# A change to a kernel

A Trainium2 kernel in raw Bass. Each change is traced through the code before it is run; then its result is given, and at the end why.

## The inputs

From the reference program:

~~~python
kernel_name = 'mk_dlrm_tower_d1_rec_r8_6b107f'
~~~

The reference program's inputs, by name, type and shape:

~~~text
r_dense_features: float32 [512, 128]
ids: int32 [512, 26]
tbl_0: float32 [125000, 128]
tbl_1: float32 [12500, 128]
tbl_2: float32 [1000, 128]
tbl_3: float32 [12500, 128]
tbl_4: float32 [1000, 128]
tbl_5: float32 [1250, 128]
tbl_6: float32 [1000, 128]
tbl_7: float32 [12500, 128]
tbl_8: float32 [1250, 128]
tbl_9: float32 [1250, 128]
tbl_10: float32 [12500, 128]
tbl_11: float32 [1250, 128]
tbl_12: float32 [1250, 128]
tbl_13: float32 [1000, 128]
tbl_14: float32 [1000, 128]
tbl_15: float32 [1250, 128]
tbl_16: float32 [1250, 128]
tbl_17: float32 [1000, 128]
tbl_18: float32 [1000, 128]
tbl_19: float32 [12500, 128]
tbl_20: float32 [1250, 128]
tbl_21: float32 [12500, 128]
tbl_22: float32 [12500, 128]
tbl_23: float32 [1000, 128]
tbl_24: float32 [1000, 128]
tbl_25: float32 [1250, 128]
W_top1: float32 [607, 512]
b_top1: float32 [512]
W_top2: float32 [512, 256]
b_top2: float32 [256]
W_top3: float32 [256, 1]
~~~

## The kernel

This version passes the check below.

~~~python
from contextlib import ExitStack
import numpy as np
import concourse.bass as bass
from concourse import mybir
F32 = mybir.dt.float32
F32R = mybir.dt.float32r
I32 = mybir.dt.int32
ALU = mybir.AluOpType
ACT = mybir.ActivationFunctionType
P = 128
BATCH, DIM, FIELDS = 512, 128, 26
TILES = BATCH // P
SLOTS = FIELDS + 1
HALF = (SLOTS - 1) // 2
H1, H2 = 512, 256
ONEHOT = [2, 4, 6, 13, 14, 17, 18, 23]
GATHERED = [f for f in range(FIELDS) if f not in ONEHOT]
NOH = len(ONEHOT)
FIXED = 1 + NOH
OH_ROWS = 1000
OH_PART = 125
OH_CH = OH_ROWS // OH_PART
DVE_CH = [OH_CH - 1 - j % 2 for j in range(NOH)]
GROUP = [4, 3, 3, 3, 3, 2]
GROUPS = len(GROUP)
GROUP_AT = [sum(GROUP[:i]) for i in range(GROUPS + 1)]
assert GROUP_AT[-1] == len(GATHERED) and GROUPS % 2 == 0 and GROUPS == NOH - 2 and SLOTS % 2 == 1
NEAR = SLOTS - HALF
ZCH = 3
ZF = SLOTS // ZCH
ZK = ZF * HALF
ETS = SLOTS + 1
BLK = 32
QUADS = P // BLK
NT1, NT2 = H1 // P, H2 // P
def slot_fields():
    return [0] + [1 + f for f in ONEHOT] + [1 + f for f in GATHERED]
def w1_pair_rows():
    of = slot_fields()
    rows = []
    for f in range(SLOTS):
        for step in range(1, HALF + 1):
            a, b = sorted((of[f], of[(f + step) % SLOTS]))
            if a == 0:
                rows.append(DIM + b - 1)
            else:
                i, j = a - 1, b - 1
                rows.append(DIM + FIELDS + i * FIELDS - i * (i + 1) // 2 + j - i - 1)
    return rows
def dlrm_tower(nc, ids, ids_oh, dense_t, oh_tables, tables, w1_pairs, w1_dense, w2, w3, b1, b2, ident, rows, out):
    ctx = ExitStack()
    with ctx:
        def sb(name, shape, dt=F32):
            return ctx.enter_context(nc.sbuf_tensor(name, shape, dt))
        def psum(name, shape):
            return ctx.enter_context(nc.psum_tensor(name, shape, F32))
        def sem(name):
            return ctx.enter_context(nc.semaphore(name))
        ids_sb = sb("ids_sb", [P, TILES * FIELDS], I32)
        ids_bc = sb("ids_bc", [OH_PART, NOH, BATCH], I32)
        ident_sb = sb("ident_sb", [P, P])
        rows_sb = sb("rows_sb", [OH_PART, 2 * OH_CH + 1])
        raw = sb("raw", [OH_PART, 2, OH_CH * DIM])
        hi = sb("hi", [OH_PART, 2, OH_CH, DIM], F32R)
        lo = sb("lo", [OH_PART, 2, OH_CH, DIM], F32R)
        onehot = sb("onehot", [OH_PART, 2, OH_CH, BATCH], F32R)
        dist = sb("dist", [OH_PART, BATCH])
        fixed = sb("fixed", [P, FIXED, BATCH])
        got = sb("got", [P, len(GATHERED), DIM])
        vecs = sb("vecs", [P, P, ETS])
        zfull = sb("zfull", [P, SLOTS + HALF, BLK])
        pairs = sb("pairs", [P, SLOTS, HALF])
        zt = sb("zt", [ZK, ZCH, P])
        w1p_sb = sb("w1p_sb", [ZK, ZCH, H1])
        w1d_sb = sb("w1d_sb", [P, 2, H1])
        w1s_sb = sb("w1s_sb", [P, H1])
        w2_sb = sb("w2_sb", [P, NT1, H2])
        w3_sb = sb("w3_sb", [P, NT2])
        b1_sb = sb("b1_sb", [P, NT1])
        b2_sb = sb("b2_sb", [P, NT2])
        h1 = sb("h1", [P, NT1, P])
        h2 = sb("h2", [P, NT2, BATCH])
        y_sb = sb("y_sb", [P, TILES])
        turn_ps = [psum(f"turn_ps{i}", [P, 512]) for i in range(2)]
        gram_ps = psum("gram_ps", [P, BLK, BLK])
        zt_ps = psum("zt_ps", [P, 512])
        h1_ps = [psum(f"h1_ps{i}", [P, 512]) for i in range(2)]
        h2_ps = psum("h2_ps", [P, 512])
        h2_at = [h2_ps[:, 0:P], h1_ps[0][:, 0:P]]
        y_ps = zt_ps[:, ZCH * P:ZCH * P + TILES]
        ids_in = sem("ids_in")
        rows_in = sem("rows_in")
        bc_in = [sem(f"bc_in{j}") for j in range(NOH)]
        table_in = [sem(f"table_in{i}") for i in range(2)]
        ident_in = sem("ident_in")
        dense_in = sem("dense_in")
        weights_in = sem("weights_in")
        gathered = [sem(f"gathered{i}") for i in range(GROUPS)]
        hi_ready = sem("hi_ready")
        lo_ready = sem("lo_ready")
        oh_dve = sem("oh_dve")
        dist_ready = sem("dist_ready")
        oh_act = sem("oh_act")
        looked_up = sem("looked_up")
        fixed_ready = sem("fixed_ready")
        turned = sem("turned")
        vecs_fixed = sem("vecs_fixed")
        vecs_moved = sem("vecs_moved")
        gram_cleared = sem("gram_cleared")
        gram_done = sem("gram_done")
        z_ready = sem("z_ready")
        near_ready = sem("near_ready")
        pairs_ready = sem("pairs_ready")
        zt_done = sem("zt_done")
        zt_ready = sem("zt_ready")
        w1_summed = sem("w1_summed")
        h1_done = sem("h1_done")
        h1a_ready = sem("h1a_ready")
        h1b_ready = sem("h1b_ready")
        h2_done = sem("h2_done")
        h2_ready = sem("h2_ready")
        h2_far_ready = sem("h2_far_ready")
        y_done = sem("y_done")
        y_ready = sem("y_ready")
        out_done = sem("out_done")
        def walk(f0, f1):
            z = zfull[:]
            return bass.AP(z.tensor, z.offset + BLK + (BLK + 1) * f0, [z.ap[0], [BLK + 1, f1 - f0], [BLK, HALF]])
        block = ctx.enter_context(nc.Block())
        @block.sync
        def _(sp):
            sp.dma_start(ids_sb[:], ids).then_inc(ids_in, 16)
            for j in range(NOH):
                if j >= 2:
                    sp.wait_ge(lo_ready, j - 1)
                sp.dma_start(ids_bc[:, j, :], ids_oh[j:j + 1, :].to_broadcast([OH_PART, BATCH])).then_inc(bc_in[j], 16)
                if j >= 1:
                    sp.dma_start(raw[:, j % 2, :], oh_tables[j]).then_inc(table_in[j % 2], 16)
                if j == 1:
                    sp.dma_start(ident_sb[:], ident).then_inc(ident_in, 16)
            sp.dma_start(fixed[:, 0, :], dense_t).then_inc(dense_in, 16)
            for there, here in ((w1p_sb, w1_pairs), (w1d_sb, w1_dense), (w2_sb, w2), (w3_sb, w3), (b1_sb, b1), (b2_sb, b2)):
                sp.dma_start(there[:], here).then_inc(weights_in, 16)
            sp.wait_ge(y_ready, 1)
            sp.dma_start(out, y_sb[:]).then_inc(out_done, 16)
            sp.wait_ge(out_done, 16)
        @block.gpsimd
        def _(pool):
            pool.wait_ge(ids_in, 16)
            for t in range(TILES):
                for i in range(GROUPS):
                    if t > 0:
                        pool.wait_ge(turned, GROUPS * (t - 1) + i + 1)
                    for k in range(GROUP_AT[i], GROUP_AT[i + 1]):
                        at = t * FIELDS + GATHERED[k]
                        nc.gpsimd.indirect_dma_start(
                            out=got[:, k, :], out_offset=None, in_=tables[k],
                            in_offset=bass.IndirectOffsetOnAxis(ap=ids_sb[:, at:at + 1], axis=0),
                        ).then_inc(gathered[i], 16)
        @block.scalar
        def _(act):
            act.dma_start(rows_sb[:], rows).then_inc(rows_in, 16)
            act.dma_start(raw[:, 0, :], oh_tables[0]).then_inc(table_in[0], 16)
            def look_up(j):
                if j < NOH:
                    act.wait_ge(table_in[j % 2], 16 * (j // 2 + 1))
                    if j >= 2:
                        act.wait_ge(looked_up, j - 1)
                    nc.scalar.activation(hi[:, j % 2].rearrange("p c d -> p (c d)"), raw[:, j % 2, :],
                                         ACT.Copy).then_inc(hi_ready, 1)
                    act.wait_ge(bc_in[j], 16)
                    act.wait_ge(rows_in, 16)
                    for c in range(DVE_CH[j], OH_CH):
                        n = sum(OH_CH - m for m in DVE_CH[:j]) + c - DVE_CH[j]
                        if n > 0:
                            act.wait_ge(oh_act, n)
                        nc.scalar.activation(dist[:], ids_bc[:, j, :], ACT.Square,
                                             bias=rows_sb[:, OH_CH + c:OH_CH + c + 1]).then_inc(dist_ready, 1)
                        act.wait_ge(dist_ready, n + 1)
                        nc.scalar.activation(onehot[:, j % 2, c, :], dist[:], ACT.Relu,
                                             bias=rows_sb[:, 2 * OH_CH:], scale=-1.0).then_inc(oh_act, 1)
                if j >= 1:
                    act.wait_ge(looked_up, j)
                    nc.scalar.activation(fixed[:, j, :], h1_ps[(j - 1) % 2][:, 0:BATCH],
                                         ACT.Copy).then_inc(fixed_ready, 1)
            def move_group(t, i):
                act.wait_ge(turned, GROUPS * t + i + 1)
                nc.scalar.activation(
                    vecs[:, :, FIXED + GROUP_AT[i]:FIXED + GROUP_AT[i + 1]].rearrange("d b s -> d s b"),
                    turn_ps[i % 2][:, 0:GROUP[i] * P].rearrange("d (s b) -> d s b", s=GROUP[i]),
                    ACT.Copy).then_inc(vecs_moved, 1)
            def move_fixed(t):
                nc.scalar.activation(vecs[:, :, 0:FIXED].rearrange("d b s -> d s b"),
                                     fixed[:, :, bass.ds(t * P, P)], ACT.Copy).then_inc(vecs_fixed, 1)
            def relu_h1a(t):
                act.wait_ge(h1_done, 2 * t + 1)
                if not (isinstance(t, int) and t == 0):
                    act.wait_ge(h2_done, NT2 * t)
                for n in range(NT1 // 2):
                    nc.scalar.activation(h1[:, n, :], h1_ps[0][:, n * P:(n + 1) * P], ACT.Relu,
                                         bias=b1_sb[:, n:n + 1]).then_inc(h1a_ready, 1)
            def relu_h2(t):
                act.wait_ge(h2_done, NT2 * t + 1)
                nc.scalar.activation(h2[:, 0, bass.ds(t * P, P)], h2_at[0], ACT.Relu, bias=b2_sb[:, 0:1]).then_inc(h2_ready, 1)
            def near_pairs(t):
                act.wait_ge(z_ready, 2 * t + 1)
                if not (isinstance(t, int) and t == 0):
                    act.wait_ge(zt_done, t)
                nc.scalar.activation(pairs[:, 0:NEAR, :], walk(0, NEAR), ACT.Copy).then_inc(near_ready, 1)
            for j in range(NOH):
                look_up(j)
                if j >= 2:
                    move_group(0, j - 2)
            act.wait_ge(fixed_ready, NOH - 1)
            act.wait_ge(dense_in, 16)
            nc.scalar.activation(vecs[:, :, 0:NOH].rearrange("d b s -> d s b"), fixed[:, 0:NOH, 0:P],
                                 ACT.Copy).then_inc(vecs_fixed, 1)
            act.wait_ge(looked_up, NOH)
            last_sum = h1_ps[(NOH - 1) % 2]
            nc.scalar.activation(vecs[:, :, NOH], last_sum[:, 0:P], ACT.Copy).then_inc(vecs_fixed, 1)
            nc.scalar.activation(fixed[:, NOH, :], last_sum[:, 0:BATCH], ACT.Copy).then_inc(fixed_ready, 1)
            act.wait_ge(weights_in, 6 * 16)
            with act.Fori(1, TILES) as t:
                act.wait_ge(gram_done, t)
                move_group(t, 0)
                move_group(t, 1)
                near_pairs(t - 1)
                act.wait_ge(fixed_ready, NOH)
                move_fixed(t)
                for i in range(2, GROUPS - 1):
                    move_group(t, i)
                relu_h1a(t - 1)
                move_group(t, GROUPS - 1)
                relu_h2(t - 1)
            near_pairs(TILES - 1)
            relu_h1a(TILES - 1)
            relu_h2(TILES - 1)
            act.wait_ge(y_done, 1)
            nc.scalar.activation(y_sb[:], y_ps, ACT.Copy).then_inc(y_ready, 1)
        @block.vector
        def _(dve):
            nc.vector.memset(gram_ps[:], 0.0).then_inc(gram_cleared, 1)
            for j in range(NOH):
                dve.wait_ge(bc_in[j], 16)
                dve.wait_ge(rows_in, 16)
                if j >= 2:
                    dve.wait_ge(looked_up, j - 1)
                for c in range(DVE_CH[j]):
                    nc.vector.tensor_scalar(onehot[:, j % 2, c, :], ids_bc[:, j, :], rows_sb[:, c:c + 1], None,
                                            ALU.is_equal).then_inc(oh_dve, 1)
                    if c == 3:
                        dve.wait_ge(hi_ready, j + 1)
                        nc.vector.tensor_tensor(lo[:, j % 2].rearrange("p c d -> p (c d)"), raw[:, j % 2, :],
                                                hi[:, j % 2].rearrange("p c d -> p (c d)"),
                                                ALU.subtract).then_inc(lo_ready, 1)
            dve.wait_ge(weights_in, 6 * 16)
            nc.vector.tensor_tensor(w1s_sb[:], w1d_sb[:, 0, :], w1d_sb[:, 1, :], ALU.add).then_inc(w1_summed, 1)
            def pair_products(t):
                later = not (isinstance(t, int) and t == 0)
                dve.wait_ge(gram_done, t + 1)
                if later:
                    dve.wait_ge(near_ready, t)
                    dve.wait_ge(pairs_ready, t)
                nc.vector.transpose(zfull[:, 0:SLOTS, :], gram_ps[:, :, 0:SLOTS].rearrange("q b g -> q g b")
                                    ).then_inc(z_ready, 1)
                nc.vector.transpose(zfull[:, SLOTS:, :], gram_ps[:, :, 0:HALF].rearrange("q b g -> q g b")
                                    ).then_inc(z_ready, 1)
                dve.wait_ge(z_ready, 2 * t + 2)
                if later:
                    dve.wait_ge(zt_done, t)
                nc.vector.tensor_copy(pairs[:, NEAR:, :], walk(NEAR, SLOTS)).then_inc(pairs_ready, 1)
            def zt_copy(t):
                dve.wait_ge(zt_done, t + 1)
                if not (isinstance(t, int) and t == 0):
                    dve.wait_ge(h1_done, 2 * t)
                nc.vector.tensor_copy(zt[:].rearrange("k c b -> k (c b)"), zt_ps[0:ZK, 0:ZCH * P]
                                      ).then_inc(zt_ready, 1)
            def relu_h1b(t):
                dve.wait_ge(h1_done, 2 * t + 2)
                if not (isinstance(t, int) and t == 0):
                    dve.wait_ge(h2_done, NT2 * t)
                for n in range(NT1 // 2, NT1):
                    m = n - NT1 // 2
                    nc.vector.tensor_scalar(h1[:, n, :], h1_ps[1][:, m * P:(m + 1) * P], b1_sb[:, n:n + 1], 0.0,
                                            ALU.add, ALU.max).then_inc(h1b_ready, 1)
            def relu_h2_far(t):
                dve.wait_ge(h2_done, NT2 * t + 2)
                nc.vector.tensor_scalar(h2[:, 1, bass.ds(t * P, P)], h2_at[1], b2_sb[:, 1:2], 0.0, ALU.add, ALU.max
                                        ).then_inc(h2_far_ready, 1)
            pair_products(0)
            zt_copy(0)
            relu_h1b(0)
            with dve.Fori(1, TILES) as t:
                pair_products(t)
                relu_h2_far(t - 1)
                zt_copy(t)
                relu_h1b(t)
            relu_h2_far(TILES - 1)
        @block.tensor
        def _(pe):
            def look_up(j):
                if j >= 2:
                    pe.wait_ge(fixed_ready, j - 1)
                for c in range(OH_CH):
                    if c < DVE_CH[j]:
                        pe.wait_ge(oh_dve, sum(DVE_CH[:j]) + c + 1)
                    else:
                        pe.wait_ge(oh_act, sum(OH_CH - m for m in DVE_CH[:j]) + c - DVE_CH[j] + 1)
                    if c == 0:
                        pe.wait_ge(hi_ready, j + 1)
                    nc.tensor.matmul(h1_ps[j % 2][:, 0:BATCH], hi[:, j % 2, c, :], onehot[:, j % 2, c, :],
                                     start=(c == 0), stop=False)
                pe.wait_ge(lo_ready, j + 1)
                for c in range(OH_CH):
                    last = nc.tensor.matmul(h1_ps[j % 2][:, 0:BATCH], lo[:, j % 2, c, :], onehot[:, j % 2, c, :],
                                            start=False, stop=(c == OH_CH - 1))
                last.then_inc(looked_up, 1)
            def turn_group(t, i):
                pe.wait_ge(gathered[i], 16 * GROUP[i] * t + 16 * GROUP[i])
                if not (isinstance(t, int) and t == 0 and i < 2):
                    pe.wait_ge(vecs_moved, GROUPS * t + i - 1)
                for k in range(GROUP[i]):
                    last = nc.tensor.transpose(turn_ps[i % 2][:, k * P:(k + 1) * P], got[:, GROUP_AT[i] + k, :],
                                               ident_sb[:])
                last.then_inc(turned, 1)
            def gram(t):
                pe.wait_ge(vecs_fixed, t + 2)
                pe.wait_ge(vecs_moved, GROUPS * t + GROUPS)
                if not (isinstance(t, int) and t == 0):
                    pe.wait_ge(z_ready, 2 * t)
                for b in range(BLK):
                    for j in range(QUADS):
                        v = vecs[:, BLK * j + b, 0:SLOTS]
                        last = nc.tensor.matmul(gram_ps[BLK * j:BLK * j + SLOTS, b, 0:SLOTS], v, v,
                                                start=True, stop=True)
                last.then_inc(gram_done, 1)
            def turn_pairs(t):
                pe.wait_ge(near_ready, t + 1)
                if not (isinstance(t, int) and t == 0):
                    pe.wait_ge(zt_ready, t)
                for c in range(ZCH):
                    if ZF * (c + 1) > NEAR >= ZF * c:
                        pe.wait_ge(pairs_ready, t + 1)
                    last = nc.tensor.transpose(zt_ps[0:ZK, c * P:(c + 1) * P],
                                               pairs[:, ZF * c:ZF * (c + 1), :].rearrange("b f s -> b (f s)"),
                                               ident_sb[:])
                last.then_inc(zt_done, 1)
            def layer1_dense(t):
                for n in range(NT1):
                    bank, col = h1_ps[n // 2], (n % 2) * P
                    if n % 2 == 0 and not (isinstance(t, int) and t == 0):
                        pe.wait_ge(h1a_ready if n == 0 else h1b_ready, NT1 // 2 * t)
                        if n == 0:
                            pe.wait_ge(h2_far_ready, t)
                    nc.tensor.matmul(bank[:, col:col + P], w1s_sb[:, n * P:(n + 1) * P],
                                     fixed[:, 0, bass.ds(t * P, P)], start=(n % 2 == 0), stop=False,
                                     skip_group_check=True)
            def layer1_pairs(t, parts):
                pe.wait_ge(zt_ready, t + 1)
                for n in parts:
                    bank, col = h1_ps[n // 2], (n % 2) * P
                    for c in range(ZCH):
                        last = nc.tensor.matmul(bank[:, col:col + P], w1p_sb[:, c, n * P:(n + 1) * P], zt[:, c, :],
                                                start=False, stop=(c == ZCH - 1), skip_group_check=True)
                    if n % 2 == 1:
                        last.then_inc(h1_done, 1)
            def layer2(t):
                if not (isinstance(t, int) and t == 0):
                    pe.wait_ge(h2_ready, t)
                for m in range(NT2):
                    for n in range(NT1):
                        if m == 0:
                            half = NT1 // 2
                            pe.wait_ge(h1a_ready if n < half else h1b_ready, half * t + n % half + 1)
                        last = nc.tensor.matmul(h2_at[m], w2_sb[:, n, m * P:(m + 1) * P],
                                                h1[:, n, :], start=(n == 0), stop=(n == NT1 - 1))
                    last.then_inc(h2_done, 1)
            def layer3(t):
                pe.wait_ge(h2_ready, t + 1)
                pe.wait_ge(h2_far_ready, t + 1)
                for m in range(NT2):
                    last = nc.tensor.matmul(y_ps[:, t:t + 1], h2[:, m, t * P:(t + 1) * P], w3_sb[:, m:m + 1],
                                            start=(m == 0), stop=(m == NT2 - 1))
                if t == TILES - 1:
                    last.then_inc(y_done, 1)
            early = {1: [(0, 0)], 2: [(0, 1)], 3: [(0, 2)], 4: [(0, 3)], 5: [(0, 4)], 6: [(0, 5), (1, 0)], 7: [(1, 1)]}
            for j in range(NOH):
                look_up(j)
                if j == 0:
                    pe.wait_ge(ident_in, 16)
                for t, i in early.get(j, []):
                    turn_group(t, i)
            pe.wait_ge(gram_cleared, 1)
            gram(0)
            pe.wait_ge(weights_in, 6 * 16)
            pe.wait_ge(w1_summed, 1)
            with pe.Fori(1, TILES) as t:
                turn_group(t, 2)
                turn_pairs(t - 1)
                turn_group(t, 3)
                layer1_dense(t - 1)
                turn_group(t, 4)
                layer1_pairs(t - 1, range(NT1 - 1))
                turn_group(t, 5)
                layer1_pairs(t - 1, [NT1 - 1])
                gram(t)
                layer2(t - 1)
                with pe.If(t < TILES - 1):
                    turn_group(t + 1, 0)
                    turn_group(t + 1, 1)
            turn_pairs(TILES - 1)
            layer1_dense(TILES - 1)
            layer1_pairs(TILES - 1, range(NT1))
            for t in range(TILES - 2):
                layer3(t)
            layer2(TILES - 1)
            layer3(TILES - 2)
            layer3(TILES - 1)
def kernel(**inputs):
    import concourse.bacc as bacc
    from concourse.bass_utils import run_bass_kernel_spmd
    a = {k: np.asarray(v) for k, v in inputs.items()}
    ids = a["ids"]
    w1 = a["W_top1"]
    row_of = (OH_CH * np.arange(OH_PART)[:, None] + np.arange(OH_CH)[None, :]).astype(np.float32)
    rows = np.concatenate([row_of, -row_of, np.ones((OH_PART, 1), np.float32)], axis=1)
    arrays = {
        "ids": ids.reshape(P, TILES * FIELDS),
        "ids_oh": np.stack([ids[:, f].reshape(P, TILES).T.reshape(BATCH) for f in ONEHOT]),
        "dense_t": a["r_dense_features"].reshape(P, TILES, DIM).transpose(2, 1, 0).reshape(DIM, BATCH),
        "oh_tables": np.stack([a[f"tbl_{f}"].reshape(OH_PART, OH_CH * DIM) for f in ONEHOT]),
        "w1_pairs": w1[w1_pair_rows()].reshape(ZCH, ZK, H1).transpose(1, 0, 2),
        "w1_dense": np.stack([w1[:DIM], w1[-DIM:]], axis=1),
        "w2": a["W_top2"].reshape(NT1, P, H2).transpose(1, 0, 2),
        "w3": a["W_top3"].reshape(NT2, P).T,
        "b1": a["b_top1"].reshape(NT1, P).T,
        "b2": a["b_top2"].reshape(NT2, P).T,
        "ident": np.eye(P, dtype=np.float32),
        "rows": rows,
    }
    for f in GATHERED:
        arrays[f"tbl_{f}"] = a[f"tbl_{f}"]
    arrays = {k: np.ascontiguousarray(v) for k, v in arrays.items()}
    nc = bacc.Bacc("TRN2", target_bir_lowering=False, num_devices=1)
    d = {k: nc.dram_tensor(k, v.shape, mybir.dt.from_np(v.dtype), kind="ExternalInput").ap()
         for k, v in arrays.items()}
    y = nc.dram_tensor("y", (BATCH, 1), F32, kind="ExternalOutput").ap()
    dlrm_tower(nc, d["ids"], d["ids_oh"], d["dense_t"], [d["oh_tables"][j] for j in range(NOH)],
               [d[f"tbl_{f}"] for f in GATHERED], d["w1_pairs"], d["w1_dense"], d["w2"], d["w3"],
               d["b1"], d["b2"], d["ident"], d["rows"], y.rearrange("(p t) o -> p (t o)", t=TILES))
    r = run_bass_kernel_spmd(nc, [arrays], core_ids=[0])
    return r.results[0]["y"]
~~~

## The check

Each version is built for the chip and then run in the instruction-level simulator with its race detector on. The run must end, and the outputs must be finite and agree with the reference within bounds. A version can fail by a data race, a semaphore race, a deadlock, NaN or inf, wrong values, a read of memory that it has not written, or a refusal by the build. The simulator fills memory that was never written with NaN and refuses most reads of bytes that still belong to an earlier tile.

## Change 1, to the kernel above

~~~diff
--- before.py
+++ after.py
@@ -11,7 +11,6 @@
 BATCH, DIM, FIELDS = 512, 128, 26
 TILES = BATCH // P
 SLOTS = FIELDS + 1
-HALF = (SLOTS - 1) // 2
 H1, H2 = 512, 256
 ONEHOT = [2, 4, 6, 13, 14, 17, 18, 23]
 GATHERED = [f for f in range(FIELDS) if f not in ONEHOT]
@@ -24,11 +23,24 @@
 GROUP = [4, 3, 3, 3, 3, 2]
 GROUPS = len(GROUP)
 GROUP_AT = [sum(GROUP[:i]) for i in range(GROUPS + 1)]
-assert GROUP_AT[-1] == len(GATHERED) and GROUPS % 2 == 0 and GROUPS == NOH - 2 and SLOTS % 2 == 1
-NEAR = SLOTS - HALF
+LATE_GROUPS = 2
+EARLY_GROUPS = GROUPS - LATE_GROUPS
+EARLY = FIXED + GROUP_AT[EARLY_GROUPS]
+LATE = SLOTS - EARLY
+HALF = EARLY // 2
+LATE_HALF = (LATE - 1) // 2
 ZCH = 3
-ZF = SLOTS // ZCH
-ZK = ZF * HALF
+ZK = HALF * HALF
+ZB = HALF * (HALF - 1)
+ZL = LATE * EARLY
+ZC = ZL + LATE * LATE_HALF
+assert GROUP_AT[-1] == len(GATHERED) and GROUPS % 2 == 0 and GROUPS == NOH - 2
+assert EARLY % 2 == 0 and LATE % 2 == 1 and ZC <= ZK <= P
+Z_WRAP = EARLY
+Z_LATE = Z_WRAP + HALF - 1
+Z_LATE_WRAP = Z_LATE + LATE
+Z_ROWS = Z_LATE_WRAP + LATE_HALF
+Z_STEPS = 4
 ETS = SLOTS + 1
 BLK = 32
 QUADS = P // BLK
@@ -36,16 +48,23 @@
 def slot_fields():
     return [0] + [1 + f for f in ONEHOT] + [1 + f for f in GATHERED]
 def w1_pair_rows():
+    chunks = [
+        [(f, f + step) for f in range(HALF) for step in range(1, HALF + 1)],
+        [(f, (f + step) % EARLY) for f in range(HALF, EARLY) for step in range(1, HALF)],
+        [(EARLY + k, f) for k in range(LATE) for f in range(EARLY)]
+        + [(EARLY + k, EARLY + (k + step) % LATE) for k in range(LATE) for step in range(1, LATE_HALF + 1)],
+    ]
     of = slot_fields()
     rows = []
-    for f in range(SLOTS):
-        for step in range(1, HALF + 1):
-            a, b = sorted((of[f], of[(f + step) % SLOTS]))
+    for chunk in chunks:
+        rows.append([])
+        for f, g in chunk:
+            a, b = sorted((of[f], of[g]))
             if a == 0:
-                rows.append(DIM + b - 1)
+                rows[-1].append(DIM + b - 1)
             else:
                 i, j = a - 1, b - 1
-                rows.append(DIM + FIELDS + i * FIELDS - i * (i + 1) // 2 + j - i - 1)
+                rows[-1].append(DIM + FIELDS + i * FIELDS - i * (i + 1) // 2 + j - i - 1)
     return rows
 def dlrm_tower(nc, ids, ids_oh, dense_t, oh_tables, tables, w1_pairs, w1_dense, w2, w3, b1, b2, ident, rows, out):
     ctx = ExitStack()
@@ -68,8 +87,8 @@
         fixed = sb("fixed", [P, FIXED, BATCH])
         got = sb("got", [P, len(GATHERED), DIM])
         vecs = sb("vecs", [P, P, ETS])
-        zfull = sb("zfull", [P, SLOTS + HALF, BLK])
-        pairs = sb("pairs", [P, SLOTS, HALF])
+        zfull = sb("zfull", [P, Z_ROWS, BLK])
+        pairs = sb("pairs", [P, ZCH, ZK])
         zt = sb("zt", [ZK, ZCH, P])
         w1p_sb = sb("w1p_sb", [ZK, ZCH, H1])
         w1d_sb = sb("w1d_sb", [P, 2, H1])
@@ -109,8 +128,9 @@
         gram_cleared = sem("gram_cleared")
         gram_done = sem("gram_done")
         z_ready = sem("z_ready")
-        near_ready = sem("near_ready")
-        pairs_ready = sem("pairs_ready")
+        pairs_padded = sem("pairs_padded")
+        pairs_act = sem("pairs_act")
+        pairs_dve = sem("pairs_dve")
         zt_done = sem("zt_done")
         zt_ready = sem("zt_ready")
         w1_summed = sem("w1_summed")
@@ -123,9 +143,13 @@
         y_done = sem("y_done")
         y_ready = sem("y_ready")
         out_done = sem("out_done")
-        def walk(f0, f1):
+        def walk(row, slot, count, steps):
             z = zfull[:]
-            return bass.AP(z.tensor, z.offset + BLK + (BLK + 1) * f0, [z.ap[0], [BLK + 1, f1 - f0], [BLK, HALF]])
+            return bass.AP(z.tensor, z.offset + BLK * row + slot, [z.ap[0], [BLK + 1, count], [BLK, steps]])
+        chunk0 = pairs[:, 0, :].rearrange("b (f s) -> b f s", s=HALF), walk(1, 0, HALF, HALF)
+        chunk1 = pairs[:, 1, 0:ZB].rearrange("b (f s) -> b f s", s=HALF - 1), walk(HALF + 1, HALF, HALF, HALF - 1)
+        late_early = pairs[:, 2, 0:ZL].rearrange("b (k f) -> b k f", f=EARLY), zfull[:, Z_LATE:Z_LATE + LATE, 0:EARLY]
+        late_late = pairs[:, 2, ZL:ZC].rearrange("b (k s) -> b k s", s=LATE_HALF), walk(Z_LATE + 1, EARLY, LATE, LATE_HALF)
         block = ctx.enter_context(nc.Block())
         @block.sync
         def _(sp):
@@ -194,19 +218,18 @@
                                      fixed[:, :, bass.ds(t * P, P)], ACT.Copy).then_inc(vecs_fixed, 1)
             def relu_h1a(t):
                 act.wait_ge(h1_done, 2 * t + 1)
-                if not (isinstance(t, int) and t == 0):
-                    act.wait_ge(h2_done, NT2 * t)
                 for n in range(NT1 // 2):
                     nc.scalar.activation(h1[:, n, :], h1_ps[0][:, n * P:(n + 1) * P], ACT.Relu,
                                          bias=b1_sb[:, n:n + 1]).then_inc(h1a_ready, 1)
             def relu_h2(t):
                 act.wait_ge(h2_done, NT2 * t + 1)
                 nc.scalar.activation(h2[:, 0, bass.ds(t * P, P)], h2_at[0], ACT.Relu, bias=b2_sb[:, 0:1]).then_inc(h2_ready, 1)
-            def near_pairs(t):
-                act.wait_ge(z_ready, 2 * t + 1)
-                if not (isinstance(t, int) and t == 0):
-                    act.wait_ge(zt_done, t)
-                nc.scalar.activation(pairs[:, 0:NEAR, :], walk(0, NEAR), ACT.Copy).then_inc(near_ready, 1)
+            def early_pairs(t):
+                act.wait_ge(z_ready, Z_STEPS * t + 1)
+                nc.scalar.activation(*chunk0, ACT.Copy).then_inc(pairs_act, 1)
+            def late_pairs(t):
+                act.wait_ge(z_ready, Z_STEPS * t + 3)
+                nc.scalar.activation(*late_early, ACT.Copy).then_inc(pairs_act, 1)
             for j in range(NOH):
                 look_up(j)
                 if j >= 2:
@@ -220,19 +243,33 @@
             nc.scalar.activation(vecs[:, :, NOH], last_sum[:, 0:P], ACT.Copy).then_inc(vecs_fixed, 1)
             nc.scalar.activation(fixed[:, NOH, :], last_sum[:, 0:BATCH], ACT.Copy).then_inc(fixed_ready, 1)
             act.wait_ge(weights_in, 6 * 16)
-            with act.Fori(1, TILES) as t:
+            act.wait_ge(fixed_ready, NOH)
+            with act.Fori(1, TILES - 1) as t:
                 act.wait_ge(gram_done, t)
                 move_group(t, 0)
                 move_group(t, 1)
-                near_pairs(t - 1)
-                act.wait_ge(fixed_ready, NOH)
+                early_pairs(t - 1)
+                late_pairs(t - 1)
                 move_fixed(t)
                 for i in range(2, GROUPS - 1):
                     move_group(t, i)
                 relu_h1a(t - 1)
                 move_group(t, GROUPS - 1)
                 relu_h2(t - 1)
-            near_pairs(TILES - 1)
+            act.wait_ge(gram_done, TILES - 1)
+            move_group(TILES - 1, 0)
+            move_group(TILES - 1, 1)
+            early_pairs(TILES - 2)
+            late_pairs(TILES - 2)
+            move_fixed(TILES - 1)
+            for i in range(2, EARLY_GROUPS):
+                move_group(TILES - 1, i)
+            relu_h1a(TILES - 2)
+            for i in range(EARLY_GROUPS, GROUPS):
+                move_group(TILES - 1, i)
+            early_pairs(TILES - 1)
+            relu_h2(TILES - 2)
+            late_pairs(TILES - 1)
             relu_h1a(TILES - 1)
             relu_h2(TILES - 1)
             act.wait_ge(y_done, 1)
@@ -240,6 +277,8 @@
         @block.vector
         def _(dve):
             nc.vector.memset(gram_ps[:], 0.0).then_inc(gram_cleared, 1)
+            nc.vector.memset(pairs[:, 1, ZB:], 0.0).then_inc(pairs_padded, 1)
+            nc.vector.memset(pairs[:, 2, ZC:], 0.0).then_inc(pairs_padded, 1)
             for j in range(NOH):
                 dve.wait_ge(bc_in[j], 16)
                 dve.wait_ge(rows_in, 16)
@@ -255,22 +294,30 @@
                                                 ALU.subtract).then_inc(lo_ready, 1)
             dve.wait_ge(weights_in, 6 * 16)
             nc.vector.tensor_tensor(w1s_sb[:], w1d_sb[:, 0, :], w1d_sb[:, 1, :], ALU.add).then_inc(w1_summed, 1)
-            def pair_products(t):
-                later = not (isinstance(t, int) and t == 0)
+            def turn_gram(rows, g0, g1):
+                nc.vector.transpose(zfull[:, rows:rows + g1 - g0, :], gram_ps[:, :, g0:g1].rearrange("q b g -> q g b")
+                                    ).then_inc(z_ready, 1)
+            def early_products(t):
                 dve.wait_ge(gram_done, t + 1)
-                if later:
-                    dve.wait_ge(near_ready, t)
-                    dve.wait_ge(pairs_ready, t)
-                nc.vector.transpose(zfull[:, 0:SLOTS, :], gram_ps[:, :, 0:SLOTS].rearrange("q b g -> q g b")
-                                    ).then_inc(z_ready, 1)
-                nc.vector.transpose(zfull[:, SLOTS:, :], gram_ps[:, :, 0:HALF].rearrange("q b g -> q g b")
-                                    ).then_inc(z_ready, 1)
-                dve.wait_ge(z_ready, 2 * t + 2)
-                if later:
-                    dve.wait_ge(zt_done, t)
-                nc.vector.tensor_copy(pairs[:, NEAR:, :], walk(NEAR, SLOTS)).then_inc(pairs_ready, 1)
+                if not (isinstance(t, int) and t == 0):
+                    dve.wait_ge(pairs_act, 2 * t)
+                    dve.wait_ge(pairs_dve, 2 * t)
+                    dve.wait_ge(zt_done, 2 * t)
+                turn_gram(0, 0, EARLY)
+                turn_gram(Z_WRAP, 0, HALF - 1)
+            def late_products(t):
+                if isinstance(t, int) and t == TILES - 1:
+                    dve.wait_ge(gram_done, TILES + 1)
+                turn_gram(Z_LATE, EARLY, SLOTS)
+                turn_gram(Z_LATE_WRAP, EARLY, EARLY + LATE_HALF)
+            def early_pairs(t):
+                dve.wait_ge(z_ready, Z_STEPS * t + 2)
+                nc.vector.tensor_copy(*chunk1).then_inc(pairs_dve, 1)
+            def late_pairs(t):
+                dve.wait_ge(z_ready, Z_STEPS * t + 4)
+                nc.vector.tensor_copy(*late_late).then_inc(pairs_dve, 1)
             def zt_copy(t):
-                dve.wait_ge(zt_done, t + 1)
+                dve.wait_ge(zt_done, 2 * t + 2)
                 if not (isinstance(t, int) and t == 0):
                     dve.wait_ge(h1_done, 2 * t)
                 nc.vector.tensor_copy(zt[:].rearrange("k c b -> k (c b)"), zt_ps[0:ZK, 0:ZCH * P]
@@ -287,14 +334,31 @@
                 dve.wait_ge(h2_done, NT2 * t + 2)
                 nc.vector.tensor_scalar(h2[:, 1, bass.ds(t * P, P)], h2_at[1], b2_sb[:, 1:2], 0.0, ALU.add, ALU.max
                                         ).then_inc(h2_far_ready, 1)
-            pair_products(0)
+            early_products(0)
+            late_products(0)
+            early_pairs(0)
+            late_pairs(0)
             zt_copy(0)
             relu_h1b(0)
-            with dve.Fori(1, TILES) as t:
-                pair_products(t)
+            with dve.Fori(1, TILES - 1) as t:
+                early_products(t)
+                late_products(t)
+                early_pairs(t)
+                late_pairs(t)
                 relu_h2_far(t - 1)
                 zt_copy(t)
                 relu_h1b(t)
+            early_products(TILES - 1)
+            early_pairs(TILES - 1)
+            relu_h2_far(TILES - 2)
+            dve.wait_ge(zt_done, 2 * TILES - 1)
+            dve.wait_ge(h1_done, 2 * (TILES - 1))
+            nc.vector.tensor_copy(zt[:, 0:2, :].rearrange("k c b -> k (c b)"), zt_ps[0:ZK, 0:2 * P]).then_inc(zt_ready, 1)
+            late_products(TILES - 1)
+            late_pairs(TILES - 1)
+            dve.wait_ge(zt_done, 2 * TILES)
+            nc.vector.tensor_copy(zt[:, 2, :], zt_ps[0:ZK, 2 * P:3 * P]).then_inc(zt_ready, 1)
+            relu_h1b(TILES - 1)
             relu_h2_far(TILES - 1)
         @block.tensor
         def _(pe):
@@ -323,50 +387,43 @@
                     last = nc.tensor.transpose(turn_ps[i % 2][:, k * P:(k + 1) * P], got[:, GROUP_AT[i] + k, :],
                                                ident_sb[:])
                 last.then_inc(turned, 1)
-            def gram(t):
+            def gram(slots, columns):
+                for b in range(BLK):
+                    for j in range(QUADS):
+                        last = nc.tensor.matmul(gram_ps[BLK * j:BLK * j + slots, b, columns[0]:columns[1]],
+                                                vecs[:, BLK * j + b, 0:slots],
+                                                vecs[:, BLK * j + b, columns[0]:columns[1]], start=True, stop=True)
+                last.then_inc(gram_done, 1)
+            def whole_gram(t):
                 pe.wait_ge(vecs_fixed, t + 2)
                 pe.wait_ge(vecs_moved, GROUPS * t + GROUPS)
                 if not (isinstance(t, int) and t == 0):
-                    pe.wait_ge(z_ready, 2 * t)
-                for b in range(BLK):
-                    for j in range(QUADS):
-                        v = vecs[:, BLK * j + b, 0:SLOTS]
-                        last = nc.tensor.matmul(gram_ps[BLK * j:BLK * j + SLOTS, b, 0:SLOTS], v, v,
-                                                start=True, stop=True)
-                last.then_inc(gram_done, 1)
-            def turn_pairs(t):
-                pe.wait_ge(near_ready, t + 1)
-                if not (isinstance(t, int) and t == 0):
-                    pe.wait_ge(zt_ready, t)
-                for c in range(ZCH):
-                    if ZF * (c + 1) > NEAR >= ZF * c:
-                        pe.wait_ge(pairs_ready, t + 1)
-                    last = nc.tensor.transpose(zt_ps[0:ZK, c * P:(c + 1) * P],
-                                               pairs[:, ZF * c:ZF * (c + 1), :].rearrange("b f s -> b (f s)"),
-                                               ident_sb[:])
-                last.then_inc(zt_done, 1)
+                    pe.wait_ge(z_ready, Z_STEPS * t)
+                gram(SLOTS, (0, SLOTS))
+            def turn_pairs(t, chunks):
+                for c in chunks:
+                    pe.wait_ge(pairs_act if c == 0 else pairs_dve, 2 * t + 1 if c < 2 else 2 * t + 2)
+                    if c == 2:
+                        pe.wait_ge(pairs_act, 2 * t + 2)
+                    last = nc.tensor.transpose(zt_ps[0:ZK, c * P:(c + 1) * P], pairs[:, c, :], ident_sb[:])
+                    if c > 0:
+                        last.then_inc(zt_done, 1)
             def layer1_dense(t):
                 for n in range(NT1):
                     bank, col = h1_ps[n // 2], (n % 2) * P
-                    if n % 2 == 0 and not (isinstance(t, int) and t == 0):
-                        pe.wait_ge(h1a_ready if n == 0 else h1b_ready, NT1 // 2 * t)
-                        if n == 0:
-                            pe.wait_ge(h2_far_ready, t)
                     nc.tensor.matmul(bank[:, col:col + P], w1s_sb[:, n * P:(n + 1) * P],
                                      fixed[:, 0, bass.ds(t * P, P)], start=(n % 2 == 0), stop=False,
                                      skip_group_check=True)
-            def layer1_pairs(t, parts):
-                pe.wait_ge(zt_ready, t + 1)
+            def layer1_pairs(t, parts, chunks):
+                pe.wait_ge(zt_ready, t + 2 if isinstance(t, int) and t == TILES - 1 and 2 in chunks else t + 1)
                 for n in parts:
                     bank, col = h1_ps[n // 2], (n % 2) * P
-                    for c in range(ZCH):
+                    for c in chunks:
                         last = nc.tensor.matmul(bank[:, col:col + P], w1p_sb[:, c, n * P:(n + 1) * P], zt[:, c, :],
                                                 start=False, stop=(c == ZCH - 1), skip_group_check=True)
-                    if n % 2 == 1:
+                    if n % 2 == 1 and 2 in chunks:
                         last.then_inc(h1_done, 1)
             def layer2(t):
-                if not (isinstance(t, int) and t == 0):
-                    pe.wait_ge(h2_ready, t)
                 for m in range(NT2):
                     for n in range(NT1):
                         if m == 0:
@@ -375,6 +432,9 @@
                         last = nc.tensor.matmul(h2_at[m], w2_sb[:, n, m * P:(m + 1) * P],
                                                 h1[:, n, :], start=(n == 0), stop=(n == NT1 - 1))
                     last.then_inc(h2_done, 1)
+            def banks_free(t):
+                pe.wait_ge(h2_ready, t + 1)
+                pe.wait_ge(h2_far_ready, t + 1)
             def layer3(t):
                 pe.wait_ge(h2_ready, t + 1)
                 pe.wait_ge(h2_far_ready, t + 1)
@@ -391,26 +451,48 @@
                 for t, i in early.get(j, []):
                     turn_group(t, i)
             pe.wait_ge(gram_cleared, 1)
-            gram(0)
+            pe.wait_ge(pairs_padded, 2)
+            whole_gram(0)
             pe.wait_ge(weights_in, 6 * 16)
             pe.wait_ge(w1_summed, 1)
-            with pe.Fori(1, TILES) as t:
+            pe.wait_ge(fixed_ready, NOH)
+            with pe.Fori(1, TILES - 1) as t:
                 turn_group(t, 2)
-                turn_pairs(t - 1)
+                turn_pairs(t - 1, range(ZCH))
                 turn_group(t, 3)
                 layer1_dense(t - 1)
                 turn_group(t, 4)
-                layer1_pairs(t - 1, range(NT1 - 1))
+                layer1_pairs(t - 1, range(NT1 - 1), range(ZCH))
                 turn_group(t, 5)
-                layer1_pairs(t - 1, [NT1 - 1])
-                gram(t)
+                layer1_pairs(t - 1, [NT1 - 1], range(ZCH))
+                whole_gram(t)
                 layer2(t - 1)
-                with pe.If(t < TILES - 1):
-                    turn_group(t + 1, 0)
-                    turn_group(t + 1, 1)
-            turn_pairs(TILES - 1)
-            layer1_dense(TILES - 1)
-            layer1_pairs(TILES - 1, range(NT1))
+                turn_group(t + 1, 0)
+                turn_group(t + 1, 1)
+                banks_free(t - 1)
+            last_tile = TILES - 1
+            turn_group(last_tile, 2)
+            turn_pairs(last_tile - 1, range(ZCH))
+            layer1_dense(last_tile - 1)
+            layer1_pairs(last_tile - 1, range(NT1 - 1), range(ZCH))
+            turn_group(last_tile, 3)
+            layer1_pairs(last_tile - 1, [NT1 - 1], range(ZCH))
+            pe.wait_ge(vecs_fixed, last_tile + 2)
+            pe.wait_ge(vecs_moved, GROUPS * last_tile + EARLY_GROUPS)
+            pe.wait_ge(z_ready, Z_STEPS * last_tile)
+            gram(EARLY, (0, EARLY))
+            turn_group(last_tile, 4)
+            turn_group(last_tile, 5)
+            layer2(last_tile - 1)
+            pe.wait_ge(vecs_moved, GROUPS * TILES)
+            pe.wait_ge(z_ready, Z_STEPS * last_tile + 2)
+            gram(SLOTS, (EARLY, SLOTS))
+            turn_pairs(last_tile, [0, 1])
+            banks_free(last_tile - 1)
+            layer1_dense(last_tile)
+            layer1_pairs(last_tile, range(NT1), [0, 1])
+            turn_pairs(last_tile, [2])
+            layer1_pairs(last_tile, range(NT1), [2])
             for t in range(TILES - 2):
                 layer3(t)
             layer2(TILES - 1)
@@ -424,12 +506,15 @@
     w1 = a["W_top1"]
     row_of = (OH_CH * np.arange(OH_PART)[:, None] + np.arange(OH_CH)[None, :]).astype(np.float32)
     rows = np.concatenate([row_of, -row_of, np.ones((OH_PART, 1), np.float32)], axis=1)
+    w1_pairs = np.zeros((ZK, ZCH, H1), w1.dtype)
+    for c, chunk in enumerate(w1_pair_rows()):
+        w1_pairs[:len(chunk), c, :] = w1[chunk]
     arrays = {
         "ids": ids.reshape(P, TILES * FIELDS),
         "ids_oh": np.stack([ids[:, f].reshape(P, TILES).T.reshape(BATCH) for f in ONEHOT]),
         "dense_t": a["r_dense_features"].reshape(P, TILES, DIM).transpose(2, 1, 0).reshape(DIM, BATCH),
         "oh_tables": np.stack([a[f"tbl_{f}"].reshape(OH_PART, OH_CH * DIM) for f in ONEHOT]),
-        "w1_pairs": w1[w1_pair_rows()].reshape(ZCH, ZK, H1).transpose(1, 0, 2),
+        "w1_pairs": w1_pairs,
         "w1_dense": np.stack([w1[:DIM], w1[-DIM:]], axis=1),
         "w2": a["W_top2"].reshape(NT1, P, H2).transpose(1, 0, 2),
         "w3": a["W_top3"].reshape(NT2, P).T,
~~~

### Trace

1. The hunks in order.
- Constants: HALF=11, EARLY=9+13=22, LATE=5, LATE_HALF=2, ZK=121, ZB=110, ZL=110, ZC=120, Z_WRAP=22, Z_LATE=32, Z_LATE_WRAP=37, Z_ROWS=39, Z_STEPS=4.
- `w1_pair_rows`: three chunks.
- Buffers: `zfull` 39 rows, `pairs` [P,3,121], `zt`/`w1p_sb` on 121 partitions.
- Semaphores: `pairs_padded`, `pairs_act`, `pairs_dve`; `walk` and four views.
- ACT: `relu_h1a` loses a wait; new `early_pairs`/`late_pairs`; loop to TILES-1 plus a peeled tail.
- DVE: pad memsets, split transposes and copies, peeled tail.
- PE: `gram` takes columns, `turn_pairs` takes chunks, waits removed from `turn_pairs`, `layer1_dense`, `layer2`; `banks_free` added; peeled tail.
- Host: zero-padded `w1_pairs`.

2. Constants and views. 121+110+120=351=27·26/2, so every pair appears once if the views match.
- `walk(1,0,11,11)` reads row 1+f+s, slot f, last row 21: pair (f, f+s+1).
- `walk(12,11,11,10)` reads row 12+f+s, slot 11+f, last row 31; rows 22..31 hold columns 0..9 by `turn_gram(Z_WRAP, 0, HALF - 1)`, which is the modulo in the host list.
- `zfull[:, 32:37, 0:22]` is (22+k, f).
- `walk(33,22,5,2)` ends at row 38; rows 37,38 hold columns 22,23.

Flattened orders f·11+s, f·10+s, k·22+f and 110+2k+s equal the host lists. Values match.

3. Pads and space. `pairs[:, 1, 110:]` and `pairs[:, 2, 120:]` are zeroed on DVE, and PE has `pe.wait_ge(pairs_padded, 2)` before any transpose of `pairs`. The weights there are zero too. `pairs` grows 1404→1452 B while `zfull` drops 5120→4992 B, so space shrinks. The transposes give 121 output partitions of 128 columns; the copies go PSUM→SBUF on DVE, as fp32.

4. z_ready counts. Each tile gives four increments: rows 0..21, 22..31, 32..36, 37..38. chunk0 needs the first (ACT waits 4t+1), chunk1 the first two (4t+2), late_early the third (4t+3), late_late the fourth (4t+4). All match, and DVE waits on its own semaphore before reading its own output, as the Trainium skill on VectorE asks.

5. Can `zfull` or `pairs` be overwritten early? `early_products(t)` waits `pairs_act` 2t, `pairs_dve` 2t and `zt_done` 2t. `turn_pairs` increments `zt_done` after chunks 1 and 2, so 2t means all transposes of tile t-1 completed. ACT has lost its direct `zt_done` wait, but it starts on z_ready 4t+1, which comes from a transpose issued after DVE's wait. Ordered for t=1, 2 and 3.

6. `relu_h1a` without `h2_done`. At t=1 ACT waits h1_done≥3. PE raises it in trip 2's `layer1_pairs(1)`, after trip 1's `layer2(0)`. The Trainium skill on TensorE says matmuls complete in program order, so the reads of `h1` are over. Tile 2: the tail's `layer1_pairs(2)` follows `layer2(1)`. Tile 3: h1_done 7 follows `layer2(2)`. Closed.

7. Removed PE waits.
- `turn_pairs(t)` overwriting `zt_ps`: `layer1_pairs(t-1)` already waited zt_ready≥t.
- `layer1_dense(t)` overwriting `h1_ps`: `layer2(t-1)` waited h1a/h1b up to 2t, and `banks_free(t-1)` waits h2_ready≥t and h2_far_ready≥t, covering `h2_at[1]` in `h1_ps[0]`. In the tail, `banks_free(last_tile - 1)` stands before `layer1_dense(last_tile)`.
- `layer2(t)` overwriting `h2_ps`: the same `banks_free`.
- First trip: `pe.wait_ge(fixed_ready, NOH)` covers the last ACT read of `h1_ps[1]`.

8. Can `banks_free` inside the loop deadlock? Trip t=1 needs h2_ready 1 and h2_far_ready 1. ACT trip 1 reaches `relu_h2(0)` after move_group(1,5) and h1_done 1, both already produced. DVE trip 1 needs gram_done 2 (`whole_gram(1)`, just issued), pairs_act 2 and zt_done 2, then h2_done 2. None depends on later PE work. Trip 2 is the same. PE then has turned (3,0),(3,1), waiting vecs_moved 17, already met.

9. Tail, PE against ACT and DVE.
- (3,2) waits vecs_moved 19: ACT passes gram_done≥3 and moves group 0.
- `turn_pairs(2)` needs pairs_act 6, pairs_dve 6: ACT does early/late_pairs(2) next, DVE did its pair in trip 2. zt_done becomes 6, zt_ready 3, h1_done 5.
- (3,3) waits 20; then h1_done 6.
- The early gram needs vecs_fixed 5 (2 + three move_fixed), vecs_moved 22, z_ready 12: ACT does move_fixed(3), moves 2 and 3. gram_done 4.
- (3,4),(3,5) wait 21, 22. `layer2(2)` needs h1a 6 and h1b 6; h2_done 6.
- ACT moves 4, 5: vecs_moved 24. DVE makes z_ready 14. The late gram gives gram_done 5.
- `turn_pairs(3,[0,1])` needs pairs_act 7, pairs_dve 7: ACT `early_pairs(3)` on z_ready 13, DVE on 14. zt_done 7 = `2 * TILES - 1`.
- DVE copies two chunks, zt_ready 4; PE's [0,1] call waits t+1=4.
- DVE late_products waits gram_done 5, z_ready 16; pairs_act 8, pairs_dve 8; chunk 2 gives zt_done 8, zt_ready 5, and the [2] call waits t+2=5. h1_done 7, 8. `relu_h1b(3)` needs 8 and h2_done 6.

No cycle.

10. PSUM banks in the tail. Could the late gram collide with DVE's early transposes on the gram banks? PE waits `Z_STEPS * last_tile + 2`=14, after both. Could chunk 2's transpose meet DVE reading chunks 0 and 1 of `zt_ps`? The [0,1] layer1 call in between waits zt_ready 4. `layer3` writes `y_ps` in that bank only after zt_ready 5. Closed.

11. Data in the split gram. The early call writes partitions 32j..32j+21, columns 0..21. Rows 22..26 there keep tile 2's finite values; they reach `zfull` slots 22..26 of rows 0..31, which chunk0 (slots 0..10) and chunk1 (11..21) never read. The late call has 27 stationary columns, so columns 22..26 are complete. ACT writes `vecs` slots 22..26 only after `turned` 23 and 24, which PE raises after the early gram's reads of 0..21.

12. Accumulation. `layer1_dense(3)` starts each h1 bank once, and only non-start matmuls follow in them until `layer2(3)`; the chunk 2 transpose lands in the zt bank. The sum over chunks [0,1] then [2] is kept. `layer2(2)`'s start in `h1_ps[0]` precedes `layer1_dense(3)`.

13. Weighing. No fault was found. The riskiest access is the late gram writing banks that DVE reads for the early transposes; `pe.wait_ge(z_ready, Z_STEPS * last_tile + 2)` closes it. The next is the indirect ordering of ACT's chunk0 write, closed by DVE's `dve.wait_ge(zt_done, 2 * t)`. The forecast is that the version passes.

Verdict before the run: it passes the check (chance of passing: 92 in 100).

### Result

The version passed the check.

## Why change 1 passed

A near version failed with a data race:

~~~text
PsumBankConflict: PSUM bank conflict (core 0): PE WRITE(gram_ps) and the earlier DVE READ(gram_ps) both use PSUM bank 2, partitions 0-31, and nothing orders them: the earlier instruction is DVE instruction #95 and engine PE is only synchronized with DVE instructions through #93.
Prior Instruction I-717 : DVE StreamTranspose out=[dt.float32@zfull_set+704:[[1248, 128], [1, 320]]] in=[dt.float32@gram_ps_set:[[1024, 128], [1, 10], [32, 32]]]  update:S[z_ready]++1
[cut]
~~~

From that version to this one:

~~~diff
--- before.py
+++ after.py
@@ -486,4 +486,5 @@
             layer2(last_tile - 1)
             pe.wait_ge(vecs_moved, GROUPS * TILES)
+            pe.wait_ge(z_ready, Z_STEPS * last_tile + 2)
             gram(SLOTS, (EARLY, SLOTS))
             turn_pairs(last_tile, [0, 1])
~~~

The most exposed place is the last tile's split gram. PE issues `gram(EARLY, (0, EARLY))`, DVE starts transposing columns 0 to 21 out of `gram_ps`, and PE then writes columns 22 to 26 into the same banks and quadrants. The columns are disjoint, but the Trainium skill's page on PSUM says collisions go by bank and 32-partition quadrant, not by address.

`pe.wait_ge(z_ready, Z_STEPS * last_tile + 2)` holds the late gram back until z_ready is 14. That means 12 from three whole tiles plus the two early transposes.

The near version lacks exactly this line. Its message names DVE #95, a read of 10 columns by 32 blocks, written at `zfull` offset 704 = 22·32. That is `turn_gram(Z_WRAP, 0, HALF - 1)` for the last tile, against a PE write of `gram_ps` in bank 2, likely the late gram. PE's other waits reach DVE only through #93, likely the last `relu_h1b` instruction of tile 2, which `layer2(last_tile - 1)` waits for. `pe.wait_ge(vecs_moved, GROUPS * TILES)` counts ACT moves and orders none of the last tile's DVE reads.

In the other direction, `dve.wait_ge(gram_done, TILES + 1)` holds the late transposes until gram_done is 5.

On a chip. No chip run of this version is shown, and a pass in the simulator leaves that open.

The trace in hindsight. The forecast was right, and step 10 decided it: it asked about the late gram against DVE's early transposes and closed that with z_ready 14, the very line the near version drops. Step 13 ranked it as the riskiest access.

Step 8 is false in a detail: "PE then has turned (3,0),(3,1), waiting vecs_moved 17". The wait is `GROUPS * t + i - 1`, so (3,0) waits 17 and (3,1) waits 18. Both are met, since `whole_gram(2)` already waited 18.

The other counts hold on recount: 351 pairs, z_ready 12, 14 and 16, vecs_moved 22 and 24, zt_done 7 and 8, zt_ready 4 and 5. The pass settles the deadlock question of steps 8 and 9 and the stale slots of step 11 for the simulator.

To carry over. When a PSUM producer is split so that a reader starts on the first part, check that the second part's writes wait for every read of the first part in the same bank and quadrant, even when the columns are disjoint.
